# A change to a kernel

A Trainium2 kernel in raw Bass. Each change is traced through the code before it is run; then its result is given, and at the end why.

## The inputs

The reference program's inputs, by name, type and shape:

~~~text
L0_attn_a_x: float32 [8, 512, 128]
L0_attn_a_w_qkv: float32 [384, 128]
L0_attn_a_b_qkv: float32 [384]
L0_attn_a_w_out: float32 [128, 128]
L0_attn_a_b_out: float32 [128]
L0_attn_b_Wq: float32 [128, 128]
L0_attn_b_Wk: float32 [128, 128]
L0_attn_b_Wv: float32 [128, 128]
L0_attn_b_Wo: float32 [128, 128]
L0_ffn_w_gate: int32 [384, 128]
L0_ffn_w_up: int32 [384, 128]
L0_ffn_w_down: int32 [128, 384]
~~~

## The kernel

This version passes the check below. Parts that the changes do not touch are left out, as marked.

~~~python
import math
from contextlib import ExitStack
import concourse.bass as bass
from concourse import mybir
ALU = mybir.AluOpType
ACT = mybir.ActivationFunctionType
F32 = mybir.dt.float32
BF16 = mybir.dt.bfloat16
I32 = mybir.dt.int32
AX_X = mybir.AxisListType.X
P = 128
EPS = 1e-5
NEG = -1e30
QSCALE = 8.0 ** -0.5
# ... lines 15 to 17 left out
def hybrid_block(nc, x, w_qkv, b_qkv, w_out, b_out, wq_b, wk_b, wv_b, wo_b, w_gate, w_up, w_down, out):
    B, T, D = x.shape
    H, HD = 16, D // 16
    NT = T // P
# ... lines 22 to 27 left out
    HPO = H // 2
# ... lines 29 to 33 left out
    A_SC = AL + NPAIR * HD
    A_MX = A_SC + 3
    B_SC = NPAIR * HD
# ... lines 37 to 39 left out
    with ExitStack() as ctx:
        def sb(name, shape, dt=F32):
            return ctx.enter_context(nc.sbuf_tensor(name, shape, dt))
        def sem(name):
            return ctx.enter_context(nc.semaphore(name))
        bank = [ctx.enter_context(nc.psum_tensor(f"bank{i}", [P, 512], F32)) for i in range(8)]
        identf = sb("identf", [P, P])
        identb = sb("identb", [P, P], BF16)
        onesf = sb("onesf", [P, P])
# ... lines 49 to 85 left out
        kst = [k_stacks[64 * s:64 * s + 64, :, :] for s in range(2)]
        nm = [sb(f"nm{s}", [P, NT, H]) for s in range(2)]
        qsm = sb("qsm", [64, H, T], BF16)
        nmf = [sb(f"nmf{s}", [H, T]) for s in range(2)]
        nmr = [sb(f"nmr{s}", [H, T]) for s in range(2)]
# ... lines 91 to 96 stand in the diff
        gated = sb("gated", [P, 2, FC, T])
        alibi_i = gated[0:1, :, :, :].rearrange("p a c t -> p (a c t)")[:, 0:AL * T].bitcast(I32).rearrange(
            "p (a t) -> p a t", a=AL)
        ktok = sb("ktok", [P, 2, NT, P])
        n2 = sb("n2", [P, 2, NT, H])
# ... lines 102 to 118 left out
        NE = 8
        E = setup[:, :].rearrange("p (n t) -> p n t", n=NE)
# ... lines 121 to 125 left out
        lnZ = sb("lnZ", [P, H, NT])
        thr = sb("thr", [P, H, NT])
        acc = sb("acc", [P, H, NT])
        rz = sb("rz", [P, H, NT])
        t1 = sb("t1", [P, H, NT])
# ... lines 131 to 137 stand in the diff
        rank = sb("rank", [P, NT])
        rank2 = sb("rank2", [P, NT])
        sel = sb("sel", [P, NT, HH])
        kcat = sb("kcat", [P, NK])
        krest = sb("krest", [P, NK])
        kcp = sb("kcp", [P, 3, NK], BF16)
        kcst = sb("kcst", [64, H, NK], BF16)
        vcat = sb("vcat", [P, H, HD])
        vsm = sb("vsm", [P, H, HD + 1])
# ... lines 147 to 186 left out
        s_ma = [sem(f"maxima_act_steps{s}") for s in range(2)]
# ... lines 188 to 190 left out
        s_p = [sem(f"probabilities{s}") for s in range(2)]
        s_pv = [sem(f"heads_weighted{s}") for s in range(2)]
        s_rzo = [sem(f"sums_inverted{s}") for s in range(2)]
        s_o = [sem(f"heads_normalised{s}") for s in range(2)]
# ... lines 195 to 207 left out
        s_nnm = sem("norm_maxima")
        s_ew = sem("norm_exponentials")
        s_rzw = sem("norm_sums_inverted")
        s_wn = sem("token_weights")
        s_wt = sem("token_weights_transposed")
# ... lines 213 to 218 stand in the diff
        s_cat = sem("compressed_in_place")
        s_bs = sem("full_scores")
        s_bm = sem("full_maxima")
        s_be = sem("full_exponentials")
        s_bz = sem("full_log_sums")
        s_bt = sem("clip_thresholds")
        s_bn = sem("entropy_sums")
        s_brz = sem("full_sums_inverted")
        s_bi = sem("influences")
        s_imp = sem("importance_steps")
# ... lines 229 to 237 left out
        PT_AT = {0: 0, 1: T, 3: T + T - P, 2: 2 * T}
        def stack_rows(st_, j, base):
            return st_[base + j * HD:base + (j + 1) * HD, :, :]
        with nc.Block() as block:
            @block.sync
            def _(sp):
# ... lines 244 to 255 left out
                sp.dma_start(bv[:, :], b_qkv[2 * P:3 * P].rearrange("(a n) -> a n", a=1).broadcast_to([P, P])
                             ).then_inc(s_w, DMA)
                sp.dma_start(bo[:, :], b_out.rearrange("(a n) -> a n", a=1).broadcast_to([P, P])).then_inc(s_w, DMA)
                sp.wait_ge(s_cdve, 2)
                ones_row = alibi[:, AL:AL + 1, :].broadcast_to([1, H, T])
                q_rows = (alibi[:, 0:1, :], alibi[:, AL:AL + 1, :], alibi[:, 1:2, :], alibi[:, AL:AL + 1, :])
                k_rows = (alibi[:, AL:AL + 1, :], alibi[:, 2:3, :], alibi[:, AL:AL + 1, :], alibi[:, 3:4, :])
                for r in range(AL):
                    sp.dma_start(qst[0][r:r + 1, :, :], q_rows[r].broadcast_to([1, H, T])).then_inc(s_rows, DMA)
                    sp.dma_start(kst[0][r:r + 1, :, :], k_rows[r].broadcast_to([1, H, T])).then_inc(s_rows, DMA)
                for r in range(3):
                    sp.dma_start(kst[0][A_SC + r:A_SC + r + 1, :, :], ones_row).then_inc(s_rows, DMA)
                    sp.dma_start(kcst[B_SC + r:B_SC + r + 1, :, :],
                                 alibi[:, AL:AL + 1, 0:NK].broadcast_to([1, H, NK])).then_inc(s_rows, DMA)
                sp.wait_ge(s_rows, (2 * AL + 6) * DMA)
            @block.gpsimd
            def _(pool):
                pool.memset(identf[:, :], 0.0)
                pool.memset(identb[:, :], 0.0)
                pool.memset(onesf[:, :], 1.0)
# ... lines 276 to 280 left out
                pool.memset(vA[:, :, :, :], 1.0)
# ... lines 282 to 285 left out
                pool.affine_select(out=identf[:, :], in_=identf[:, :], compare_op=ALU.not_equal, fill=1.0, base=0,
# ... lines 287 to 307 left out
            def _(act):
                act.preload_act_table_set("natural_log_exp_and_others")
                for n, dst in enumerate((wqkvT[:, 0:P], wqkvT[:, P:2 * P], wqkvT[:, 2 * P:3 * P], woutT[:, :])):
                    act.wait_ge(s_wtr, n + 1)
                    act.activation(dst, bank[n][:, 0:P], ACT.Copy).then_inc(s_wev, 1)
                for i, w in enumerate((wgT, wuT, wdT)):
                    for c in range(FC):
                        n = 4 + i * FC + c
                        act.wait_ge(s_wtr, n + 1)
                        act.activation(w[:, c, :], bank[n % 8][:, 0:P], ACT.Copy).then_inc(s_wev, 1)
            @block.vector
            def _(dve):
                dve.wait_ge(s_const, 3)
# ... lines 321 to 326 stand in the diff
            def _(pe):
                pe.wait_ge(s_const, 3)
                pe.wait_ge(s_w, 14 * DMA)
                for n in range(4):
                    pe.transpose(bank[n][:, 0:P], wload[:, n, :], identf[:, :]).then_inc(s_wtr, 1)
                pe.wait_ge(s_wfp, 1)
                for i in range(3):
                    for c in range(FC):
                        n = 4 + i * FC + c
                        if n >= 8:
                            pe.wait_ge(s_wev, n - 7)
                        pe.transpose(bank[n % 8][:, 0:P], wfp[:, i, c * P:(c + 1) * P], identf[:, :]).then_inc(s_wtr, 1)
# ... lines 339 to 349 stand in the diff
        def s1_heads(n):
            return range(2 * n, 2 * n + 2) if n < H // 2 else ()
        def s2_heads(n):
            return range(2 * (n - S2_AT), 2 * (n - S2_AT) + 2) if S2_AT <= n < S2_AT + H // 2 else ()
        CAUSAL = (((3, 0),), ((0, 0), (2, P)), ((1, 0),))
        def one_pass(i, a, p, m, s):
            with nc.Block() as block:
                @block.sync
                def _(sp):
# ... lines 359 to 362 left out
                    if s:
                        for j, pt in enumerate(Q_PART):
                            sp.dma_start(qsm[j * HD:(j + 1) * HD, :, :],
                                         part_dram[1][bass.ds(i - 2, 1), :, 0, pt, :].rearrange(
                                             "a (h d) t -> (a d) h t", d=HD)).then_inc(s_qsm, DMA)
# ... lines 368 to 374 left out
                        for j, pt in enumerate(K_PART):
                            sp.dma_start(stack_rows(kcst, j, 0),
                                         kcp_dram[:, pt, :].rearrange("(h d) t -> d h t", d=HD)).then_inc(s_kc, DMA)
                    if m:
# ... lines 379 to 384 left out
                        for k, (stk, parts) in enumerate(((qst[1], Q_PART), (kst[1], K_PART))):
                            for j, pt in enumerate(parts):
                                sp.dma_start(stack_rows(stk, j, 0),
                                             part_dram[1][bass.ds(i - 1, 1), :, k, pt, :].rearrange(
                                                 "a (h d) t -> (a d) h t", d=HD)).then_inc(s_stack[1], DMA)
# ... lines 390 to 403 left out
                    if p:
# ... lines 405 to 410 left out
                        for k, (stk, parts) in enumerate(((qst[0], Q_PART), (kst[0], K_PART))):
                            for j, pt in enumerate(parts):
                                sp.dma_start(stack_rows(stk, j, AL),
                                             part_dram[0][0][:, k, pt, :].rearrange("(h d) t -> d h t", d=HD)
# ... lines 415 to 425 left out
                def _(pool):
                    def ln(u):
                        pool.wait_ge(s_mv[u], 1)
                        pool.tensor_tensor(ve[u][:, :], mv[u][:, :, 1], eps[:, :], ALU.add).then_inc(s_ve[u], 1)
# ... lines 430 to 443 left out
                    def max_rest(k):
                        pool.wait_ge(s_ma[k], 2)
                        pool.tensor_tensor(nmr[k][:, :], nmf[k][:, :], nmp[k][:, 0, :], ALU.subtract
                                           ).then_inc(s_mp[k], 1)
                    def max_low(k):
# ... lines 449 to 454 stand in the diff
                        pool.wait_ge(s_ka, 2)
                        pool.tensor_tensor(kcp[:, 2, :], krest[:, :], kcp[:, 1, :], ALU.subtract).then_inc(s_kp, 1)
                    if m:
                        ln(2)
                        rests(1)
                        lows(1)
                        for c in range(2):
                            pool.wait_ge(s_vt[1], c + 1)
                            pool.tensor_tensor(kw[:, c, :, :], ktok[:, c, :, :], ktok[:, c, :, :], ALU.mult
                                               ).then_inc(s_sq, 1)
                    for n in range(NMAIN):
                        if m:
                            h, t = n // NT, n % NT
# ... lines 468 to 473 stand in the diff
                            max_low(0)
                        if s and n == 10:
                            max_rest(1)
                        if s and n == 11:
# ... lines 478 to 480 left out
                        if p and n == 46:
# ... lines 482 to 484 left out
                            for t in range(NT):
                                last = pool.tensor_tensor(xbo[:, t, :], xs[0][:, t, :], bo[:, :], ALU.add)
                            last.then_inc(s_xbo, 1)
                        if p and n == 50:
                            ln(0)
                        if s and n == 54:
                            ln(3)
                        if p and n == 60:
# ... lines 493 to 498 stand in the diff
                        act.wait_ge(s_xt[u], 1)
                        act.activation(xnT[u // 2][:, :], ps[:, :], ACT.Copy).then_inc(s_xe[u], 1)
                    def qk(k, c, ps):
                        act.wait_ge(s_proj[k], c + 1)
                        if k == 0 and c == 0 and m:
                            act.wait_ge(s_rest[1], 4)
                        if k == 0:
                            act.activation(qf[k][:, c, :], ps[:, :], ACT.Identity,
                                           bias=bqk[:, 1:2] if c else bqs[:, 0:1],
                                           scale=1.0 if c else QSCALE).then_inc(s_qf[k], 1)
                        else:
                            act.activation(qf[k][:, c, :], ps[:, :], ACT.Copy, scale=1.0 if c else QSCALE
                                           ).then_inc(s_qf[k], 1)
                    def high(k, c):
# ... lines 513 to 515 left out
                        act.activation(part[k][:, c, 0, :], qf[k][:, c, :], ACT.Copy).then_inc(s_hi[k], 1)
                    def mid(k, c):
                        act.wait_ge(s_rest[k], c + 1)
                        act.activation(part[k][:, c, 1, :], rest[k][:, c, :], ACT.Copy).then_inc(s_hi[k], 1)
                    def max_high(k):
                        act.wait_ge(s_mt[k], 1)
                        act.activation(nmf[k][:, :], bank[7][0:H, :], ACT.Copy).then_inc(s_ma[k], 1)
                        act.wait_ge(s_ma[k], 1)
                        act.activation(nmp[k][:, 0, :], nmf[k][:, :], ACT.Copy).then_inc(s_ma[k], 1)
# ... lines 525 to 530 stand in the diff
                    def gate(k, c, ps):
                        act.wait_ge(s_g[k], c + 1)
                        act.activation(gated[:, k, c, :], ps[:, :], ACT.Copy).then_inc(s_gc[k], 1)
                    def silu(k):
                        act.wait_ge(s_gc[k], FC)
                        act.activation(gated[:, k, :, :], gated[:, k, :, :], ACT.Silu).then_inc(s_sil[k], 1)
                        act.preload_act_table_set("natural_log_exp_and_others")
                    if s:
                        act.activation(kcp[:, 0, :], kcat[:, :], ACT.Copy).then_inc(s_ka, 1)
                        act.activation(vsm[0:NK, :, 0:HD], vcat[0:NK, :, :], ACT.Copy).then_inc(s_vs, 1)
                        act.wait_ge(s_kp, 1)
                        act.activation(kcp[:, 1, :], krest[:, :], ACT.Copy).then_inc(s_ka, 1)
                    if m:
# ... lines 544 to 549 left out
                        act.activation(ktok[:, 0, :, :].rearrange("p t d -> p (t d)"), bank[6][:, :], ACT.Copy
# ... lines 551 to 553 left out
                        act.activation(ktok[:, 1, :, :].rearrange("p t d -> p (t d)"), bank[6][:, :], ACT.Copy
# ... lines 555 to 559 left out
                        act.activation(nroot[:, :, :, :], nln[:, :, :, :], ACT.Exp, scale=0.5).then_inc(s_root, 1)
# ... lines 561 to 564 left out
                        for c in range(2):
                            act.wait_ge(s_ew, c + 1)
                            act.wait_ge(s_rzw, c + 1)
                            act.activation(ew[:, c, :], ew[:, c, :], ACT.Copy, scale=rzw[:, c:c + 1]
                                           ).then_inc(s_wn, 1)
                        act.wait_ge(s_wt, 1)
                        act.activation(wt[:, :, :, :].rearrange("p i t h -> p (i t h)"), bank[6][:, 0:2 * NT * H],
                                       ACT.Copy).then_inc(s_wte, 1)
                        act.wait_ge(s_wte, 1)
                        act.activation(wrep[:, :, :].rearrange("p t (h d) -> p (t h) d", d=HD),
                                       wt[:, 0, :, :].rearrange("p t (h a) -> p (t h) a", a=1).broadcast_to(
                                           [P, NT * H, HD]), ACT.Copy).then_inc(s_wrep, 1)
                    for n in range(NMAIN):
                        if a:
# ... lines 579 to 582 left out
                            for u in a2_tiles(n):
                                h, c = u // 3, u % 3
                                if h >= 2:
                                    act.wait_ge(s_pv[0], h - 1)
                                act.wait_ge(s_s2[0], u + 1)
                                act.activation(pT[h % 2][:, c * T:c * T + WIDTH[c]], bank[3 + u % 2][:, 0:WIDTH[c]],
                                               ACT.Exp).then_inc(s_p[0], 1)
                        if s:
# ... lines 591 to 594 left out
                            for h in s2_heads(n):
                                if h >= 2:
                                    act.wait_ge(s_pv[1], h - 1)
                                act.wait_ge(s_s2[1], h + 1)
                                act.activation(p2[h % 2][0:NK, :], bank[3 + h % 2][0:NK, :], ACT.Exp
                                               ).then_inc(s_p[1], 1)
                        if m:
                            h, t = n // NT, n % NT
# ... lines 603 to 615 stand in the diff
                                ln(1, bank[7])
                            if 48 <= n < 48 + FC:
                                gate(0, n - 48, bank[7])
                            if n == 48 + FC:
                                silu(0)
# ... lines 621 to 629 left out
                        if p:
# ... lines 631 to 635 left out
                                qk(0, 1, bank[7])
                                high(0, 0)
                            if n == 60:
                                high(0, 1)
                            if n == 61:
# ... lines 641 to 646 stand in the diff
                        for t in range(NT):
                            last = dve.bn_stats(st[u][:, t, :], (xs[0], xs[1], xs[2], xs[3])[u][:, t, :])
                        last.then_inc(s_st[u], 1)
                        dve.wait_ge(s_st[u], 1)
                        for t in range(NT):
                            last = dve.bn_aggr(mv[u][:, t, :], st[u][:, t, :])
                        last.then_inc(s_mv[u], 1)
                    def normalise(u):
# ... lines 655 to 659 left out
                        for t in range(NT):
                            last = dve.tensor_scalar(xn[u // 2][:, t, :], xs[u][:, t, :], mv[u][:, t, 0:1],
                                                     rstd[u][:, t:t + 1], ALU.subtract, ALU.mult)
                        last.then_inc(s_xn[u], 1)
                    def causal_maxima(h):
                        for c, parts in enumerate(CAUSAL):
                            u = 3 * h + c
                            dve.wait_ge(s_s1[0], u + 1)
                            for t, at in parts:
                                last = dve.tensor_reduce(nm[0][:, t, h:h + 1],
                                                         bank[3 + u % 2][:, at:at + (t + 1) * P], AX_X, ALU.max,
                                                         negate=True)
# ... lines 672 to 678 stand in the diff
                            last = dve.tensor_tensor(
# ... lines 680 to 685 stand in the diff
                                          before[:, :, :].rearrange("p t d -> p (t d)"), ALU.add
                                          ).then_inc(s_xr[u], 1)
                    def hidden(k, c, ps):
                        dve.wait_ge(s_g[k], FC + c + 1)
                        dve.wait_ge(s_sil[k], 1)
                        dve.tensor_tensor(gated[:, k, c, :], ps[:, :], gated[:, k, c, :], ALU.mult
                                          ).then_inc(s_hid[k], 1)
                    def entropy(n):
                        h, t = n // NT, n % NT
                        if n:
                            dve.wait_ge(s_bn, n)
                        dve.wait_ge(s_bt, n + 1)
                        dve.scalar_tensor_tensor(out=junk[:, :], in0=RING[n % RN][:, :], scalar=thr[:, h, t:t + 1],
                                                 in1=E[:, n % NE, :], op0=ALU.max, op1=ALU.mult,
                                                 accum_out=acc[:, h, t:t + 1]).then_inc(s_bn, 1)
                        if t == NT - 1:
                            dve.reciprocal(rz[:, h, :], Z[:, h, :]).then_inc(s_brz, 1)
                    if m:
                        stats(2)
                    for h in range(H):
# ... lines 706 to 711 left out
                        if h == 7:
                            dve.wait_ge(s_sq, 2)
                            dve.tensor_reduce(n2[:, :, :, :].rearrange("p i t h -> p (i t h)"),
                                              kw[:, :, :, :].rearrange("p i t (h d) -> p (i t h) d", d=HD), AX_X,
                                              ALU.add).then_inc(s_n2, 1)
# ... lines 717 to 719 left out
                        if h == 8:
                            dve.wait_ge(s_root, 2)
                            dve.reciprocal(nrec[:, :, :, :], nroot[:, :, :, :]).then_inc(s_newton, 1)
                            dve.wait_ge(s_newton, 1)
                            dve.scalar_tensor_tensor(out=nquot[:, :, :, :], in0=n2[:, :, :, :], scalar=0.5,
                                                     in1=nrec[:, :, :, :], op0=ALU.mult, op1=ALU.mult
                                                     ).then_inc(s_newton, 1)
                            dve.wait_ge(s_newton, 2)
                            dve.scalar_tensor_tensor(out=nrm[:, :, :, :], in0=nroot[:, :, :, :], scalar=0.5,
                                                     in1=nquot[:, :, :, :], op0=ALU.mult, op1=ALU.add
                                                     ).then_inc(s_nrm, 1)
                        if h in (10, 12):
                            c = (h - 10) // 2
                            dve.wait_ge(s_nt, c + 1)
                            dve.tensor_reduce(nnm[:, c:c + 1], bank[6][0:H, :], AX_X, ALU.max, negate=True
                                              ).then_inc(s_nnm, 1)
                        if h in (11, 13):
                            c = (h - 11) // 2
                            dve.wait_ge(s_ew, c + 1)
                            dve.reciprocal(rzw[:, c:c + 1], zw[:, c:c + 1]).then_inc(s_rzw, 1)
                        if h == 14:
                            dve.wait_ge(s_wte, 1)
                            dve.tensor_tensor(kw[:, :, :, :].rearrange("p i t (h d) -> p (i t h) d", d=HD),
                                              ktok[:, :, :, :].rearrange("p i t (h d) -> p (i t h) d", d=HD),
                                              wt[:, :, :, :].rearrange("p i t (h a) -> p (i t h) a", a=1
                                                                       ).broadcast_to([P, 2 * NT * H, HD]),
                                              ALU.mult).then_inc(s_kw, 1)
                    if m:
                        dve.wait_ge(s_cmp, 1)
                        dve.tensor_scalar(den[:, :], bank[6][:, L:2 * L], 1e-8, None, ALU.add)
                        dve.tensor_scalar(vden[:, :], bank[6][0:L, 3 * P:3 * P + H], 1e-8, None, ALU.add
                                          ).then_inc(s_den, 1)
                        dve.wait_ge(s_den, 1)
                        dve.reciprocal(rden[:, :], den[:, :])
                        dve.reciprocal(vrden[:, :], vden[:, :]).then_inc(s_rden, 1)
# ... lines 755 to 758 left out
                        dve.tensor_tensor(kcat[:, 0:L], bank[6][:, 0:L], rden[:, :], ALU.mult).then_inc(s_cat, 1)
                        dve.tensor_tensor(vcat[0:L, :, :],
                                          bank[6][0:L, 2 * P:3 * P].rearrange("p (h d) -> p h d", d=HD),
                                          vrden[:, :].rearrange("p (h a) -> p h a", a=1).broadcast_to([L, H, HD]),
                                          ALU.mult).then_inc(s_cat, 1)
                    for n in range(NMAIN):
                        if m:
                            h, t = n // NT, n % NT
                            dve.wait_ge(s_bs, n + 1)
                            dve.tensor_reduce(nmB[:, h, t:t + 1], RING[n % RN][:, :], AX_X, ALU.max, negate=True
                                              ).then_inc(s_bm, 1)
                            if n >= 2:
                                entropy(n - 2)
                        if s:
                            for h in s1_heads(n):
                                dve.wait_ge(s_s1[1], h + 1)
# ... lines 775 to 784 stand in the diff
                                dve.wait_ge(s_xr[1], 1)
                                stats(1)
                            if n == 46:
                                normalise(1)
                            if 52 <= n < 52 + FC:
# ... lines 790 to 794 left out
                        if s:
                            if n == 46:
                                norm_heads(1, 0)
                            if n == 50:
                                norm_heads(1, 1)
# ... lines 800 to 808 left out
                        if p:
# ... lines 810 to 814 left out
                            if n == 60:
                                dve.wait_ge(s_proj[0], 3)
                                if a:
                                    dve.wait_ge(s_pv[0], H)
                                for t in range(NT):
                                    last = dve.tensor_tensor(
                                        vA[:, t, :, 0:HD],
                                        bank[7][:, t * P:(t + 1) * P].rearrange("p (h d) -> p h d", d=HD),
                                        bv[:, :].rearrange("p (h d) -> p h d", d=HD), ALU.add)
                                last.then_inc(s_vt[0], 1)
                    if m:
                        entropy(NMAIN - 2)
                        entropy(NMAIN - 1)
                        dve.wait_ge(s_bn, NMAIN)
                        dve.wait_ge(s_brz, H)
                        dve.tensor_tensor(t1[:, :, :], acc[:, :, :], rz[:, :, :], ALU.mult).then_inc(s_imp, 1)
                        dve.wait_ge(s_imp, 1)
                        dve.scalar_tensor_tensor(out=t2[:, :, :], in0=t1[:, :, :], scalar=LOG_CLIP, in1=thr[:, :, :],
                                                 op0=ALU.add, op1=ALU.subtract).then_inc(s_imp, 1)
                        dve.wait_ge(s_imp, 2)
                        dve.scalar_tensor_tensor(out=t3[:, :, :], in0=t2[:, :, :], scalar=0.4 / 0.3, in1=rz[:, :, :],
                                                 op0=ALU.mult, op1=ALU.add).then_inc(s_imp, 1)
# ... lines 837 to 848 stand in the diff
                    if s:
                        residual(4, bank[3], s_dn[1], xs[3])
                    if m:
                        dve.wait_ge(s_rb, 1)
                        for t in range(NT):
                            dve.tensor_scalar(E[:, t, 0:T - t * P], bank[6][:, t * P:T], imp[:, t:t + 1], None,
                                              ALU.is_gt, ALU.add, accum_out=cnt[:, 0, t:t + 1])
                            dve.scalar_tensor_tensor(out=E[:, 4, t * P:(t + 1) * P],
                                                     in0=bank[6][:, t * P:(t + 1) * P], scalar=imp[:, t:t + 1],
                                                     in1=tri[:, :], op0=ALU.is_equal, op1=ALU.mult,
                                                     accum_out=cnt[:, 1, t:t + 1])
                            if t:
                                last = dve.tensor_scalar(E[:, 4 + t, 0:t * P], bank[6][:, 0:t * P],
                                                         imp[:, t:t + 1], None, ALU.is_ge, ALU.add,
# ... lines 863 to 867 left out
                        dve.tensor_tensor(rank2[:, :], cnt[:, 0, :], cnt[:, 1, :], ALU.add).then_inc(s_cnt, 1)
                        dve.wait_ge(s_cnt, 2)
                        dve.tensor_tensor(rank[:, :], rank2[:, :], cnt[:, 2, :], ALU.add).then_inc(s_cnt, 1)
# ... lines 871 to 877 left out
                        dve.tensor_copy(vcat[L:NK, :, :], bank[6][L:NK, P:2 * P].rearrange("p (h d) -> p h d", d=HD))
                @block.tensor
                def _(pe):
                    def ln(u, ps):
                        pe.wait_ge(s_xn[u], 1)
                        for t in range(NT):
                            last = pe.transpose(ps[:, t * P:(t + 1) * P], xn[u // 2][:, t, :], identf[:, :])
                        last.then_inc(s_xt[u], 1)
                    def channels_by(w, k, u, ps):
                        pe.matmul(ps[:, :], w, xnT[u // 2][:, :], start=True, stop=True).then_inc(s_proj[k], 1)
                    def tokens_by(w, k, u, ps):
                        for t in range(NT):
                            last = pe.matmul(ps[:, t * P:(t + 1) * P], xnT[u // 2][:, t * P:(t + 1) * P], w,
                                             start=True, stop=True)
                        last.then_inc(s_proj[k], 1)
                    def causal_scores(h):
                        for c, parts in enumerate(CAUSAL):
# ... lines 895 to 897 left out
                            for t, at in parts:
                                pe.matmul(bank[3 + u % 2][:, at:at + (t + 1) * P],
                                          qst[0][0:A_SC, h, t * P:(t + 1) * P], kst[0][0:A_SC, h, 0:(t + 1) * P],
                                          start=True, stop=True)
                                last = pe.matmul(bank[3 + u % 2][:, at + t * P:at + (t + 1) * P], identb[:, :],
                                                 maskqk[:, :], start=False, stop=True, skip_group_check=True)
                            last.then_inc(s_s1[0], 1)
                    def transpose_max(k):
                        for t in range(NT):
                            last = pe.transpose(bank[7][0:H, t * P:(t + 1) * P], nm[k][:, t, :], identf[:, :])
                        last.then_inc(s_mt[k], 1)
                    def causal_minus_max(u):
# ... lines 910 to 912 left out
                        elif s:
                            pe.wait_ge(s_m1[1], H)
                        for k, at in parts:
                            w = T - k * P
                            pe.matmul(bank[3 + u % 2][:, at:at + w], kst[0][0:A_MX, h, k * P:(k + 1) * P],
                                      qst[0][0:A_MX, h, k * P:T], start=True, stop=True)
                            last = pe.matmul(bank[3 + u % 2][:, at:at + P], identb[:, :], maskkq[:, :],
                                             start=False, stop=True, skip_group_check=True)
# ... lines 921 to 939 stand in the diff
                            c = ((h % HPO) * NT + t) * (HD + 1)
# ... lines 941 to 959 stand in the diff
                            pe.wait_ge(s_bn, n - RN + 1)
                        elif RING[n] is bank[6]:
                            pe.wait_ge(s_cat, 2)
# ... lines 963 to 969 stand in the diff
                    def project_out(k, w, ps):
                        pe.wait_ge(s_oe[k], 1)
                        for t in range(NT):
                            last = pe.matmul(ps[:, t * P:(t + 1) * P], oT[k][:, t * P:(t + 1) * P], w,
                                             start=True, stop=True)
                        last.then_inc(s_op[k], 1)
                    def gate(k, c, ps):
# ... lines 977 to 980 left out
                        pe.matmul(ps[:, :], wgT[:, c, :], xnT[k][:, :], start=True, stop=True).then_inc(s_g[k], 1)
                    def up(k, c, ps):
# ... lines 983 to 986 left out
                        pe.matmul(ps[:, :], wuT[:, c, :], xnT[k][:, :], start=True, stop=True).then_inc(s_g[k], 1)
                    def down(k, ps):
                        pe.wait_ge(s_hid[k], FC)
                        for t in range(NT):
                            for c in range(FC):
                                last = pe.matmul(ps[:, t * P:(t + 1) * P], gated[:, k, c, t * P:(t + 1) * P],
                                                 wdT[:, c, :], start=(c == 0), stop=(c == FC - 1))
                        last.then_inc(s_dn[k], 1)
                    for h in range(H):
# ... lines 996 to 1011 left out
                        if h in (9, 11):
# ... lines 1013 to 1018 left out
                            for t in range(NT):
                                last = pe.transpose(bank[6][0:H, t * P:(t + 1) * P], nrm[:, c, t, :], identf[:, :])
                            last.then_inc(s_nt, 1)
                        if h == 13:
                            pe.wait_ge(s_ew, 2)
                            pe.wait_ge(s_wn, 2)
                            for c in range(2):
                                for t in range(NT):
                                    at = (c * NT + t) * H
                                    last = pe.matmul(bank[6][:, at:at + H], ew[:, c, t * P:(t + 1) * P],
                                                     identf[0:H, 0:H], start=True, stop=True)
# ... lines 1030 to 1044 left out
                                last = pe.matmul(bank[6][0:L, 3 * P:3 * P + H], group[:, t, :], wt[:, 1, t, :],
                                                 start=(t == 0), stop=(t == NT - 1))
                            last.then_inc(s_cmp, 1)
                    if m:
                        pe.wait_ge(s_stack[1], 2 * NPAIR * DMA)
# ... lines 1050 to 1061 stand in the diff
                        if s:
                            for h in s1_heads(n):
                                if h >= 2:
                                    pe.wait_ge(s_m1[1], h - 1)
                                else:
# ... lines 1067 to 1075 left out
                            if n == 9:
                                pe.wait_ge(s_m1[1], H)
                                if a:
                                    pe.wait_ge(s_ma[0], 1)
                                transpose_max(1)
                        if a:
                            if n == A2_AT:
                                pe.wait_ge(s_mrow[0], DMA)
                            for u in a2_tiles(n):
                                causal_minus_max(u)
                                if u % 3 == 2 and u > 2:
# ... lines 1087 to 1092 stand in the diff
                                if a:
                                    pe.wait_ge(s_p[0], 3 * H)
                            for h in s2_heads(n):
                                if h >= 2:
                                    pe.wait_ge(s_p[1], h - 1)
# ... lines 1098 to 1103 left out
                        if a:
                            if n == 42:
                                if s:
                                    pe.wait_ge(s_ma[1], 1)
                                else:
                                    pe.wait_ge(s_ma[0], 1)
# ... lines 1110 to 1133 left out
                        if p:
# ... lines 1135 to 1139 left out
                                pe.wait_ge(s_xe[0], 1)
                                channels_by(wqkvT[:, 0:P], 0, 0, bank[7])
                            if n == 59:
                                pe.wait_ge(s_qf[0], 1)
                                channels_by(wqkvT[:, P:2 * P], 0, 0, bank[7])
# ... lines 1145 to 1155 stand in the diff
                                             stop=True)
                        last.then_inc(s_rb, 1)
                        pe.wait_ge(s_sel, 1)
                        for t in range(NT):
                            pe.matmul(bank[6][:, 0:HH], ktok[:, 0, t, :], sel[:, t, :], start=(t == 0),
# ... lines 1161 to 1179 left out
def kernel(**inputs):
# ... lines 1181 to 1195 left out
    got = tuple(r.results[0][f"out_{i}_dram"] for i in range(len(_OUTS)))
    return got[0]
~~~

## The check

Each version is built for the chip and then run in the instruction-level simulator with its race detector on. The run must end, and the outputs must be finite and agree with the reference within bounds. A version can fail by a data race, a semaphore race, a deadlock, NaN or inf, wrong values, a read of memory that it has not written, or a refusal by the build. The simulator fills memory that was never written with NaN and refuses most reads of bytes that still belong to an earlier tile.

## Change 1, to the kernel above

~~~diff
--- before.py
+++ after.py
@@ -91,6 +91,8 @@
         nmp = [sb(f"nmp{s}", [H, 3, T], BF16) for s in range(2)]
         vA = sb("vA", [P, NT, H, HD + 1])
         pT = [sb(f"pT{i}", [P, sum(WIDTH)]) for i in range(2)]
+        ov = sb("ov", [P, T])
+        rzo4 = sb("rzo4", [P, NT, 4])
         rzo = [sb(f"rzo{s}", [P, HPO, NT]) for s in range(2)]
         o = [sb(f"o{s}", [P, NT, P]) for s in range(2)]
         oT = [sb(f"oT{s}", [P, T]) for s in range(2)]
@@ -131,7 +133,7 @@
         t2 = sb("t2", [P, H, NT])
         t3 = sb("t3", [P, H, NT])
         own = sb("own", [P, NT])
-        infl = sb("infl", [P, NT])
+        psum = sb("psum", [P, T])
         imp = sb("imp", [P, NT])
         diag = sb("diag", [P, NT, P])
         cnt = sb("cnt", [P, 3, NT])
@@ -213,6 +215,10 @@
         s_wte = sem("token_weights_in_sbuf")
         s_kw = sem("weighted_tokens")
         s_wrep = sem("weights_repeated")
+        s_sc = sem("probabilities_in_place")
+        s_ov = sem("four_heads_out_of_psum")
+        s_tv = sem("four_heads_transposed")
+        s_ic = sem("influence_columns_summed")
         s_cmp = sem("compressed_sums")
         s_den = sem("compressed_denominators")
         s_rden = sem("compressed_denominators_inverted")
@@ -321,6 +327,7 @@
                 dve.tensor_copy(iota_f[:, :], iota_i[:, :]).then_inc(s_cdve, 1)
                 dve.tensor_copy(alibi[:, 0:AL, :], alibi_i[:, :, :]).then_inc(s_cdve, 1)
                 dve.wait_ge(s_w, 14 * DMA)
+                dve.memset(bank[5][:, :], 0.0)
                 dve.tensor_scalar(bqs[:, :], bqk[:, 0:1], QSCALE, None, ALU.mult).then_inc(s_cdve, 1)
                 dve.tensor_scalar(wfp[:, :, :], wint[:, :, :], 1.0 / 127.0, None, ALU.mult).then_inc(s_wfp, 1)
             @block.tensor
@@ -339,11 +346,14 @@
                 pe.wait_ge(s_wev, 4 + 3 * FC)
         RING = (bank[0], bank[1], bank[2], bank[6])
         RN = len(RING)
-        INFL_AT = HPO * NT * (HD + 1)
+        A2_AT = 8
+        OUT_W = HPO * NT * (HD + 1)
+        QROWS = 32
+        HPQ = P // QROWS
+        TURN_AT = tuple(A2_AT + (3 * HPQ * (g + 1) + 2) * 2 // 3 + 2 for g in range(H // HPQ))
         NMAIN = NT * H
         LEAD = 1
-        infl_ps = bank[5][:, INFL_AT:INFL_AT + NMAIN]
-        A2_AT = 8
+        INFL_LAG = 6
         S2_AT = 42
         def a2_tiles(n):
             return [u for u in range(3 * H) if A2_AT + (2 * u) // 3 == n]
@@ -449,6 +459,12 @@
                         pool.wait_ge(s_ma[k], 3)
                         pool.tensor_tensor(nmp[k][:, 2, :], nmr[k][:, :], nmp[k][:, 1, :], ALU.subtract
                                            ).then_inc(s_mp[k], 1)
+                    def influence(n):
+                        pool.wait_ge(s_sc, n + 1)
+                        pool.wait_ge(s_bi, n + 1)
+                        pool.tensor_tensor(psum[:, :], psum[:, :], E[:, n % NE, :], ALU.add).then_inc(s_bi, 1)
+                    if m:
+                        pool.memset(psum[:, :], 0.0).then_inc(s_bi, 1)
                     if s:
                         pool.wait_ge(s_ka, 1)
                         pool.tensor_tensor(krest[:, :], kcat[:, :], kcp[:, 0, :], ALU.subtract).then_inc(s_kp, 1)
@@ -468,6 +484,8 @@
                             pool.wait_ge(s_bz, n + 1)
                             pool.tensor_tensor(thr[:, h, t:t + 1], lnZ[:, h, t:t + 1], nmB[:, h, t:t + 1],
                                                ALU.subtract).then_inc(s_bt, 1)
+                            if n >= INFL_LAG:
+                                influence(n - INFL_LAG)
                         if a and n == 1:
                             max_rest(0)
                         if a and n == 2:
@@ -493,6 +511,9 @@
                             rests(0)
                         if p and n == 62:
                             lows(0)
+                    if m:
+                        for n in range(NMAIN - INFL_LAG, NMAIN):
+                            influence(n)
                 @block.scalar
                 def _(act):
                     def ln(u, ps):
@@ -525,6 +546,12 @@
                     def max_mid(k):
                         act.wait_ge(s_mp[k], 1)
                         act.activation(nmp[k][:, 1, :], nmr[k][:, :], ACT.Copy).then_inc(s_ma[k], 1)
+                    def probabilities(n):
+                        h, t = n // NT, n % NT
+                        act.wait_ge(s_bn, n + 1)
+                        act.wait_ge(s_brz, h + 1)
+                        act.activation(E[:, n % NE, :], E[:, n % NE, :], ACT.Copy, scale=rz[:, h, t:t + 1]
+                                       ).then_inc(s_sc, 1)
                     def out_t(k, ps):
                         act.wait_ge(s_ot[k], 1)
                         act.activation(oT[k][:, :], ps[:, :], ACT.Copy).then_inc(s_oe[k], 1)
@@ -603,13 +630,21 @@
                             act.wait_ge(s_bm, n + 1)
                             if n >= NE:
                                 act.wait_ge(s_bn, n - NE + 1)
-                                act.wait_ge(s_bi, h - 1)
+                                act.wait_ge(s_bi, n - NE + 2)
                             act.activation(E[:, n % NE, :], RING[n % RN][:, :], ACT.Exp, bias=nmB[:, h, t:t + 1],
                                            accum_out=Z[:, h, t:t + 1]).then_inc(s_be, 1)
                             act.wait_ge(s_be, n + 1)
                             act.activation(lnZ[:, h, t:t + 1], Z[:, h, t:t + 1], ACT.Ln, scale=CLIP
                                            ).then_inc(s_bz, 1)
+                            if n >= INFL_LAG:
+                                probabilities(n - INFL_LAG)
                         if a:
+                            if n in TURN_AT:
+                                g = TURN_AT.index(n)
+                                act.wait_ge(s_pv[0], HPQ * (g + 1))
+                                if g:
+                                    act.wait_ge(s_tv, g)
+                                act.activation(ov[:, :], bank[5][:, :], ACT.Copy).then_inc(s_ov, 1)
                             if n == 42:
                                 out_t(0, bank[7])
                             if n == 47:
@@ -641,6 +676,9 @@
                                 mid(0, 0)
                             if n == 62:
                                 mid(0, 1)
+                    if m:
+                        for n in range(NMAIN - INFL_LAG, NMAIN):
+                            probabilities(n)
                 @block.vector
                 def _(dve):
                     def stats(u):
@@ -672,7 +710,7 @@
                             last.then_inc(s_m1[0], 1)
                     def norm_heads(k, half):
                         dve.wait_ge(s_pv[k], (half + 1) * HPO)
-                        ps = bank[5][:, 0:INFL_AT].rearrange("p (h t e) -> p h t e", h=HPO, t=NT)
+                        ps = bank[5][:, 0:OUT_W].rearrange("p (h t e) -> p h t e", h=HPO, t=NT)
                         dve.reciprocal(rzo[k][:, :, :], ps[:, :, :, HD]).then_inc(s_rzo[k], 1)
                         dve.wait_ge(s_rzo[k], half + 1)
                         for t in range(NT):
@@ -680,6 +718,16 @@
                                 o[k][:, t, half * HPO * HD:(half + 1) * HPO * HD].rearrange("p (h d) -> p h d", d=HD),
                                 ps[:, :, t, 0:HD], rzo[k][:, :, t:t + 1].broadcast_to([P, HPO, HD]), ALU.mult)
                         last.then_inc(s_o[k], 1)
+                    def norm_four(g):
+                        dve.wait_ge(s_tv, g + 1)
+                        ps = bank[7][:, :].rearrange("p (t j e) -> p t j e", t=NT, j=HPQ)
+                        dve.reciprocal(rzo4[:, :, :], ps[:, :, :, HD]).then_inc(s_rzo[0], 1)
+                        dve.wait_ge(s_rzo[0], g + 1)
+                        dve.tensor_tensor(
+                            o[0][:, :, g * HPQ * HD:(g + 1) * HPQ * HD].rearrange("p t (j d) -> p t j d", d=HD),
+                            ps[:, :, :, 0:HD],
+                            rzo4[:, :, :].rearrange("p t (j a) -> p t j a", a=1).broadcast_to([P, NT, HPQ, HD]),
+                            ALU.mult).then_inc(s_o[0], 1)
                     def residual(u, ps, written, before):
                         dve.wait_ge(written, 1)
                         dve.tensor_tensor(xs[u][:, :, :].rearrange("p t d -> p (t d)"), ps[:, :],
@@ -775,10 +823,8 @@
                                 dve.tensor_reduce(nm[1][:, :, h], bank[3 + h % 2][:, 0:NT * NK].rearrange(
                                     "p (t k) -> p t k", t=NT), AX_X, ALU.max, negate=True).then_inc(s_m1[1], 1)
                         if a:
-                            if n == 26:
-                                norm_heads(0, 0)
-                            if n == 41:
-                                norm_heads(0, 1)
+                            if n in TURN_AT:
+                                norm_four(TURN_AT.index(n))
                             if n == 43:
                                 residual(1, bank[7], s_op[0], xbo)
                             if n == 44:
@@ -837,12 +883,10 @@
                         dve.wait_ge(s_imp, 3)
                         dve.tensor_reduce(own[:, :], t3[:, :, :].rearrange("p h t -> p t h"), AX_X, ALU.add
                                           ).then_inc(s_imp, 1)
-                        dve.wait_ge(s_bi, H)
-                        dve.tensor_reduce(infl[:, :], infl_ps.rearrange("p (h t) -> p t h", t=NT), AX_X, ALU.add
-                                          ).then_inc(s_imp, 1)
+                        dve.wait_ge(s_ic, 1)
+                        dve.wait_ge(s_imp, 4)
+                        dve.tensor_tensor(imp[:, :], own[:, :], bank[0][:, 0:NT], ALU.add).then_inc(s_imp, 1)
                         dve.wait_ge(s_imp, 5)
-                        dve.tensor_tensor(imp[:, :], own[:, :], infl[:, :], ALU.add).then_inc(s_imp, 1)
-                        dve.wait_ge(s_imp, 6)
                         for t in range(NT):
                             last = dve.tensor_scalar(diag[:, t, :], identf[:, :], imp[:, t:t + 1], None, ALU.mult)
                         last.then_inc(s_dg, 1)
@@ -921,19 +965,29 @@
                         last.then_inc(s_s2[0], 1)
                     def weigh(h):
                         pe.wait_ge(s_p[0], 3 * h + 3)
-                        if h == HPO:
-                            pe.wait_ge(s_o[0], 1)
-                        for t in range(NT):
-                            c = ((h % HPO) * NT + t) * (HD + 1)
-                            for k in range(t + 1):
-                                at = PT_AT[k] + (t - k) * P
-                                last = pe.matmul(bank[5][:, c:c + HD + 1], pT[h % 2][:, at:at + P], vA[:, k, h, :],
-                                                 start=(k == 0), stop=(k == t))
+                        if h >= HPQ and h % HPQ == 0:
+                            pe.wait_ge(s_ov, h // HPQ)
+                        q = QROWS * (h % HPQ)
+                        for k in range(NT):
+                            last = pe.matmul(bank[5][q:q + HD + 1, k * P:T], vA[:, k, h, :],
+                                             pT[h % 2][:, PT_AT[k]:PT_AT[k] + T - k * P], start=(k == 0), stop=True,
+                                             skip_group_check=(k > 0))
                         last.then_inc(s_pv[0], 1)
+                    def turn(g):
+                        pe.wait_ge(s_ov, g + 1)
+                        if g:
+                            pe.wait_ge(s_o[0], g)
+                        elif s:
+                            pe.wait_ge(s_ma[1], 1)
+                        else:
+                            pe.wait_ge(s_ma[0], 1)
+                        for t in range(NT):
+                            last = pe.transpose(bank[7][:, t * P:(t + 1) * P], ov[:, t * P:(t + 1) * P], identf[:, :])
+                        last.then_inc(s_tv, 1)
                     def weigh_hh(h):
                         pe.wait_ge(s_p[1], h + 1)
                         if h == 0 and a:
-                            pe.wait_ge(s_o[0], 2)
+                            pe.wait_ge(s_ov, H // HPQ)
                         if h == HPO:
                             pe.wait_ge(s_o[1], 1)
                         for t in range(NT):
@@ -941,19 +995,6 @@
                             last = pe.matmul(bank[5][:, c:c + HD + 1], p2[h % 2][0:NK, t * P:(t + 1) * P],
                                              vsm[0:NK, h, :], start=True, stop=True)
                         last.then_inc(s_pv[1], 1)
-                    def influence(h, tiles, n):
-                        pe.wait_ge(s_brz, h + 1)
-                        if a and n > 25:
-                            pe.wait_ge(s_o[0], 2 if n > 40 else 1)
-                        if s and n > 46:
-                            pe.wait_ge(s_o[1], 2 if n > 49 else 1)
-                        for k in tiles:
-                            for t in range(NT):
-                                last = pe.matmul(infl_ps[:, h * NT + k:h * NT + k + 1],
-                                                 E[:, (h * NT + t) % NE, k * P:(k + 1) * P], rz[:, h, t:t + 1],
-                                                 start=(t == 0), stop=(t == NT - 1))
-                        if tiles[-1] == NT - 1:
-                            last.then_inc(s_bi, 1)
                     def full_scores(n):
                         h, t = n // NT, n % NT
                         if n >= RN:
@@ -963,7 +1004,7 @@
                         pe.matmul(RING[n % RN][:, :], qst[1][0:B_SC, h, t * P:(t + 1) * P],
                                   kst[1][0:B_SC, h, :], start=True, stop=True).then_inc(s_bs, 1)
                     def transpose_out(k, ps):
-                        pe.wait_ge(s_o[k], 2)
+                        pe.wait_ge(s_o[k], 2 if k else H // HPQ)
                         for t in range(NT):
                             last = pe.transpose(ps[:, t * P:(t + 1) * P], o[k][:, t, :], identf[:, :])
                         last.then_inc(s_ot[k], 1)
@@ -1050,12 +1091,8 @@
                         for n in range(LEAD):
                             full_scores(n)
                     for n in range(NMAIN):
-                        if m:
-                            if n + LEAD < NMAIN:
-                                full_scores(n + LEAD)
-                            h, t = n // NT, n % NT
-                            if h and t >= 2:
-                                influence(h - 1, (0, 1) if t == 2 else (2, 3), n)
+                        if m and n + LEAD < NMAIN:
+                            full_scores(n + LEAD)
                         if a and n == 0:
                             pe.wait_ge(s_m1[0], 3 * H)
                             transpose_max(0)
@@ -1087,6 +1124,8 @@
                                     weigh(u // 3 - 1)
                             if n == 40:
                                 weigh(H - 1)
+                            if n in TURN_AT:
+                                turn(TURN_AT.index(n))
                         if s:
                             if n == S2_AT:
                                 pe.wait_ge(s_mrow[1], DMA)
@@ -1145,11 +1184,15 @@
                             if n == 60:
                                 pe.wait_ge(s_qf[0], 2)
                                 tokens_by(wqkvT[:, 2 * P:3 * P], 0, 0, bank[7])
-                    if m:
-                        influence(H - 1, (0, 1, 2, 3), NMAIN)
                     if s:
                         down(1, bank[3])
                     if m:
+                        pe.wait_ge(s_bn, NMAIN)
+                        pe.wait_ge(s_bi, NMAIN + 1)
+                        for t in range(NT):
+                            last = pe.matmul(bank[0][:, t:t + 1], psum[:, t * P:(t + 1) * P], onesf[:, 0:1],
+                                             start=True, stop=True)
+                        last.then_inc(s_ic, 1)
                         pe.wait_ge(s_dg, 1)
                         for t in range(NT):
                             last = pe.matmul(bank[6][:, t * P:(t + 1) * P], onesf[:, :], diag[:, t, :], start=True,
~~~

### Trace

1. Hunks, in order.
- SBUF: adds `ov` [P,T], `rzo4` [P,NT,4], `psum` [P,T]; drops `infl`.
- Semaphores: adds `s_sc`, `s_ov`, `s_tv`, `s_ic`.
- Setup vector block: a memset of `bank[5]`.
- Constants: `OUT_W`, `QROWS`, `HPQ`, `TURN_AT`, `INFL_LAG`; drops `INFL_AT` and `infl_ps`.
- GpSimd: `influence(n)` adds `E[:, n % NE, :]` into `psum`, with `s_bi` now counted per tile.
- Scalar: `probabilities(n)` scales E in place; the Exp wait on `s_bi` changes; `bank[5]` is copied to `ov` at n in `TURN_AT`.
- Vector: `norm_four(g)` replaces `norm_heads(0, ..)`; `imp` adds `bank[0][:, 0:NT]`.
- TensorE: `weigh` transposed into four quadrants of `bank[5]`; `turn(g)` through `bank[7]`; the old `influence` goes; `transpose_out` waits for 4 when k is 0; a column sum goes into `bank[0]`.

2. Constants. H = 16, P = 128; `bank[7]` of 512 columns holds T, so T = 512 and NT = 4. HPQ = 128 // 32 = 4 and HD + 1 = 9 when D = 128. `TURN_AT` = 8 + ((12(g+1)+2)*2)//3 + 2.
- g=0: 28//3 = 9, so 19.
- g=1: 52//3 = 17, so 27.
- g=2: 76//3 = 25, so 35.
- g=3: 100//3 = 33, so 43.

3. Setup memset of `bank[5]`. The PE transpose with n = 5 writes `bank[5]` after `pe.wait_ge(s_wfp, 1)`. That increment comes from the vector instruction `wfp`, two places behind the memset on the same strict FIFO queue. fp32 into PSUM is a legal vector write. The memset supplies finite rows 9 to 31 of each quadrant for the later full-bank copy.

4. Is the new `weigh` legal? Output rows start at q = 0, 32, 64 or 96 and span 9 partitions, one quadrant each. k=0 covers columns 0:512 with start, clearing only its own quadrant's bits; k = 1..3 add to columns k*128:512. The Trainium skill's PSUM page says the zero region is the bank times the quadrants written, so four heads in one bank do not clear each other. For k, `PT_AT[k]` with width T - k*P is the layout that the old reads used. Closed.

5. E ring. `influence(0)` waits `s_bi` >= 1, which the memset of `psum` gives. `influence(j)` leaves `s_bi` = j + 2. Exp n reuses the slot of tile n - 8 and waits n - 8 + 2, exactly `influence(n-8)`, run on the pool at iteration n - 2. `probabilities(n-6)` waits `s_bn` >= n - 5 and `s_brz` for its head, whose last tile is at most n - 3, treated by `entropy` at vector iteration n - 1. For its maxima and entropy that iteration needs only earlier pool and scalar work and full scores up to n - 1. First trip n = 6: tile 0, head 0, needs `entropy(3)` at vector iteration 5. No cycle. GpSimd touches only SBUF here.

6. Tail. The column sum waits `s_bn` 64 and `s_bi` 65, the last influence value (63 + 2). `bank[0]` has by then been read by the vector maxima and entropy, covered by `s_bn`, and the scalar Exp readers are upstream of those. `imp` waits `s_ic` 1 and `s_imp` 4; the later wait of 5 matches one increment fewer. Of the removed influence waits, those on `s_o` and the vector's on `s_bi` concerned `infl_ps`, which no longer exists.

7. Group 0 at n = 19. `weigh(3)` is issued at u = 14, n = 17. PE at n = 19 issues tile u = 17 and then `weigh(4)`, which waits `s_ov` >= 1. The scalar engine at n = 19 copies after `s_pv[0]` >= 4, already reachable, and `turn(0)` follows on PE. `norm_four(0)` at vector n = 19 waits `s_tv` >= 1. Groups 1 and 2 repeat this: `weigh(8)` at u = 29, n = 27, and `weigh(12)` at u = 41, n = 35. These trips advance.

8. Group 3. `weigh(15)` is at n = 40, and its turn is at n = 43. Question: what consumes `o[0]` and when? On the scalar engine, within `if a`, the order of printed lines is `if n in TURN_AT:` ... `s_ov`, then `if n == 42: out_t(0, bank[7])`. At n = 42 the first test is false (42 is not in 19, 27, 35, 43), so `out_t(0)` runs in iteration 42, and the fourth `ov` copy only in iteration 43.

9. Follow `out_t(0)`: it does `act.wait_ge(s_ot[0], 1)`. `s_ot[0]` is raised by `transpose_out(0, ..)`, which now begins with `pe.wait_ge(s_o[k], 2 if k else H // HPQ)`, so `s_o[0]` >= 4. Increments of `s_o[0]` come one each from `norm_four(0..3)`; the old `norm_heads(0, ..)` calls are removed. By n = 42 the count is 3. The fourth is `norm_four(3)` at vector iteration 43, which waits `s_tv` >= 4. `s_tv` 4 comes from `turn(3)` at PE iteration 43, which waits `s_ov` >= 4. `s_ov` 4 comes from the scalar copy in iteration 43, behind `out_t(0)` on a strict FIFO queue.

10. Does anything break the cycle? The chain is scalar n = 42 -> `s_ot[0]` -> `s_o[0]` 4 -> `s_tv` 4 -> `s_ov` 4 -> scalar n = 43. The call of `transpose_out(0)` falls in omitted lines, but its place is immaterial: the function itself needs `s_o[0]` 4. The old schedule normalised the second half at vector n = 41, before 42, so it had no such cycle. PE is held in the same way at n = 42 if the transpose sits beside its `s_ma` wait there. No schedule escapes, since every edge is a semaphore wait or queue order.

11. SBUF growth is about 4 KiB per partition; no total can be formed from the printed lines. `ov` as PE stationary fp32 with `identf` fp32 is an ordinary transpose, and its `bank[7]` output is fp32. `rzo4` and `ps` in `norm_four` have one PSUM tensor input, within the vector rule.

12. Weighing. The quadrant layout, the E ring and the tail close. The turn of group 3 is scheduled at 43 while its consumer stays at 42, giving a cycle that is certain in any pass with `a` set. It is met before any output of that pass is complete. The forecast is a deadlock.

Verdict before the run: it deadlocks (chance of passing: 3 in 100).

### Result

The version deadlocked.

~~~text
DeadlockException: Deadlock detected!
simulate(): machine quiescent with 28 timeline(s) still parked — deadlock:
  core 0 I-1198: parked on SemWait { wait: SyncWait { sync_type: semaphore, id: 185, ant_name: Some("heads_normalised0"), wait_mode: sem_ge_imm, wait_value: Some(4), wait_reg: None }, receive_overhead_ns: 29 }
  core 0 I-327: parked on SemWait { wait: SyncWait { sync_type: semaphore, id: 116, ant_name: Some("x2_ready"), wait_mode: sem_ge_imm, wait_value: Some(1), wait_reg: None }, receive_overhead_ns: 0 }
  core 0 I-354: parked on SemWait { wait: SyncWait { sync_type: semaphore, id: 125, ant_name: Some("ln_moments1"), wait_mode: sem_ge_imm, wait_value: Some(1), wait_reg: None }, receive_overhead_ns: 35 }
  core 0 I-530: parked on SemWait { wait: SyncWait { sync_type: semaphore, id: 187, ant_name: Some("o_transposed0"), wait_mode: sem_ge_imm, wait_value: Some(1), wait_reg: None }, receive_overhead_ns: 8 }
[cut]
~~~

## Trying a fix

Steps 9 and 10 found it: `heads_normalised0` waits for 4 in `transpose_out`, and `o_transposed0` waits for 1 in `out_t` at 42. The message is cut. The fourth turn must fall after `weigh(H - 1)` at 40 and before 42; capping `TURN_AT` at 41 moves all three engines together.

~~~diff
--- before.py
+++ after.py
@@ -351,5 +351,5 @@
         QROWS = 32
         HPQ = P // QROWS
-        TURN_AT = tuple(A2_AT + (3 * HPQ * (g + 1) + 2) * 2 // 3 + 2 for g in range(H // HPQ))
+        TURN_AT = tuple(min(A2_AT + (3 * HPQ * (g + 1) + 2) * 2 // 3 + 2, 41) for g in range(H // HPQ))
         NMAIN = NT * H
         LEAD = 1
~~~

The turns become 19, 27, 35 and 41. At 41 the scalar copy needs only `weigh(15)` from iteration 40, then `turn(3)` and `norm_four(3)` raise `s_o[0]` to 4 before `out_t(0)` is reached. No space or count changes. The remaining risk is a fault the deadlock hid: the four-quadrant matmuls, the influence tail, or a `bank[7]` user in left-out lines. A pass is more likely than not. Chance of passing: 82 in 100.

The patched version passed the check.

The run confirms that the deadlock is gone and that the kept hunks pass together; none was tested alone, and the patched version was not run on a chip. The patch cures the order, giving up two iterations of slack for the last turn. In a pass without `s`, "before 42" is stricter than the printed order needs: within 42 Scalar's turn test precedes `out_t`, and TensorE's precedes its block `if n == 42:`. The call of `transpose_out(0, ..)` is not printed, and a turn at 42 was not run. The forecast's "needs only `weigh(15)`" omits `act.wait_ge(s_tv, g)`, count 3. In a pass without `s`, moving the consumers later would be another way to break the cycle; it was not run.

## Why change 1 failed

The rule is in the code: a wait must not stand ahead, on the same in-order queue, of the instruction it depends on. Before the change, `norm_heads(0, 1)` read `bank[5]` directly, so no Scalar copy lay between the heads and `out_t`. The Trainium skill's PSUM page calls the Scalar queue strict FIFO, so a chip would hang too; not run.

The trace in hindsight. The forecast of a deadlock was right. Steps 8 to 10 decided it, and they hold. Step 9 rested on the unprinted call of `transpose_out`; step 10 said so, and argued correctly that the place does not matter, since the function itself waits for 4. Step 7's advance of groups 0 to 2 fits the wait at 4. The failing run stopped before the tail of step 6, so it settles nothing there; the patched version keeps those lines and passed.

To carry over. When a change moves a producer in a hand-scheduled loop, adds a queue to its chain or changes a consumer's wait count, find the last increment that the consumer needs. On every in-order queue that carries both a step towards that increment and a wait that depends on it, the step must come first, by iteration and, within one iteration, by the order of the code.
